# A change to a kernel

A Trainium2 kernel in Tile for eight cores. Each change is traced through the code before it is run; then its result is given, and at the end why.

## The inputs

From the reference program:

~~~python
kernel_name = 'mk_adaln_d2_jaxref_r8_f3b044'
~~~

The reference program's inputs, by name, type and shape, before any split over the cores:

~~~text
L0_attn_x: bfloat16 [32, 256, 128]
L0_attn_W_qkv: bfloat16 [384, 128]
L0_attn_b_qkv: bfloat16 [384]
L0_attn_W_out: bfloat16 [128, 128]
L0_attn_b_out: bfloat16 [128]
L0_ffn_Wr: bfloat16 [128, 8]
L0_ffn_W1: bfloat16 [8, 128, 512]
L0_ffn_W2: bfloat16 [8, 512, 128]
L0_c: bfloat16 [32, 128]
L0_wmod: bfloat16 [128, 768]
L1_attn_ln_scale: bfloat16 [128]
L1_attn_ln_bias: bfloat16 [128]
L1_attn_wq: bfloat16 [128, 128]
L1_attn_wk: bfloat16 [128, 128]
L1_attn_wv: bfloat16 [128, 128]
L1_ffn_rms_w: bfloat16 [128]
L1_ffn_gate_w: bfloat16 [8, 128]
L1_ffn_W1: bfloat16 [8, 128, 512]
L1_ffn_b1: bfloat16 [8, 512]
L1_ffn_W2: bfloat16 [8, 512, 128]
L1_ffn_b2: bfloat16 [8, 128]
L1_c: bfloat16 [32, 128]
L1_wmod: bfloat16 [128, 768]
~~~

## The kernel

This version passes the check below. Parts that the changes do not touch are left out, as marked.

~~~python
import math
import numpy as np
import concourse.bass as bass
from concourse.kernels.custom_comms.operand import DstId, remote_transfer
from concourse.libnrt import TRN2_NUM_CORES_PER_NODE, PhysicalAddress, logical_to_physical_core_id
from concourse.replica_groups import get_dma_mask_from_physical
from concourse import bass_isa, mybir
F32 = mybir.dt.float32
F16 = mybir.dt.float16
BF16 = mybir.dt.bfloat16
U32 = mybir.dt.uint32
ALU = mybir.AluOpType
ACT = mybir.ActivationFunctionType
AX = mybir.AxisListType
NSEQ = 4
SHIFT = 60.0
SC0 = 8 ** -0.5
SC1 = 128 ** -0.5
CORES = ("core_a", "core_b", "hbm")
def input_shard_spec():
    return {
        "L0_attn_x": (CORES, None, None),
        "L0_c": (CORES, None),
        "L1_c": (CORES, None),
    }
def _consts():
    slope = 2.0 ** (-0.5 * np.arange(16))
    ch = np.float16(slope * math.sqrt(8.0)).astype(np.float32)
# ... lines 29 to 42 left out
def kernel(tc, ins, outs):
# ... lines 44 to 48 left out
    qk_d = nc.inline_tensor(np.stack([qc_np, kc_np], 1).astype(f16), name="c_qk")
    diag_np = np.zeros((128, 16, 128), f16)
    diag_np[np.arange(128), :, np.arange(128)] = -ch
    diag_d = nc.inline_tensor(diag_np, name="c_diag")
    rel_d = nc.inline_tensor(rel_np.astype(f16), name="c_rel")
    iota_d = nc.inline_tensor(np.tile(np.arange(8, dtype=np.float32), (128, 1)), name="c_iota")
    from contextlib import ExitStack
    with ExitStack() as es:
        cst = es.enter_context(tc.tile_pool(name="cst", bufs=1))
        sb = es.enter_context(tc.tile_pool(name="sb", bufs=2))
        big = es.enter_context(tc.tile_pool(name="big", bufs=2))
        dram = es.enter_context(tc.tile_pool(name="dram", bufs=1, space=bass.MemoryType.DRAM))
        ps_s = es.enter_context(tc.tile_pool(name="ps_s", bufs=2, space=bass.MemoryType.PSUM))
        ps_w = es.enter_context(tc.tile_pool(name="ps_w", bufs=1, space=bass.MemoryType.PSUM))
        ps_f = es.enter_context(tc.tile_pool(name="ps_f", bufs=3, space=bass.MemoryType.PSUM))
        ps_o = es.enter_context(tc.tile_pool(name="ps_o", bufs=1, space=bass.MemoryType.PSUM))
        ps_y = es.enter_context(tc.tile_pool(name="ps_y", bufs=1, space=bass.MemoryType.PSUM))
        def work(dtype=F32, shape=(128, 512), pool=None):
            pool = pool or ps_w
            return pool.tile(list(shape), dtype, tag="w", name="w")
        def run(stages):
            live = [[b, i, g, n, b, e, 0] for i, (g, n, b, e) in enumerate(stages)]
            while live:
                one = min(live, key=lambda v: v[:2])
                _, _, g, n, b, e, k = one
                if next(g, "end") == "end":
                    live.remove(one)
                    continue
                one[6] = k + 1
                one[0] = min(b + (e - b) * (k + 1) / n, e - 1e-3)
        crow = cst.tile([8, 128], F32, name="crow")
        c_bf = cst.tile([8, 128], BF16, name="c_bf")
        nc.sync.dma_start(out=c_bf[0:4, :], in_=ins["L0_c"][:, :])
        nc.sync.dma_start(out=c_bf[4:8, :], in_=ins["L1_c"][:, :])
        eye32 = cst.tile([128, 128], F32, name="eye32")
        nc.scalar.dma_start(out=eye32[:], in_=eye_d[:, :])
        xbf = cst.tile([128, NSEQ, 2, 128], BF16, name="xbf")
        nc.sync.dma_start(out=xbf[:, 0], in_=ins["L0_attn_x"][0].rearrange("(j p) d -> p j d", p=128))
        wmod = cst.tile([128, 2, 768], BF16, name="wmod")
        nc.scalar.dma_start(out=wmod[:, 0], in_=ins["L0_wmod"][:, :])
        wq_raw = cst.tile([128, 4, 128], BF16, name="wq_raw")
        nc.sync.dma_start(out=wq_raw[:, 0:3], in_=ins["L0_attn_W_qkv"][:, :].rearrange("(c p) d -> p c d", p=128))
        bq_bc = cst.tile([128, 384], BF16, name="bq_bc")
        nc.scalar.dma_start(out=bq_bc[:], in_=ins["L0_attn_b_qkv"][:].partition_broadcast(128))
        nc.sync.dma_start(out=wq_raw[:, 3], in_=ins["L0_attn_W_out"][:, :])
        qkaug = [cst.tile([128, 2, 2, 512], F16, name=f"qkaug_{i}") for i in range(3)]
        nc.scalar.dma_start(out=qkaug[0][:], in_=qk_d[:, :, :, :])
        rel2 = cst.tile([128, 2, 128], F16, name="rel2")
        nc.sync.dma_start(out=rel2[:, 0], in_=rel_d[:, :])
        nc.sync.dma_start(out=rel2[:, 1], in_=rel_d[:, :])
        nc.sync.dma_start(out=xbf[:, 1:NSEQ], in_=ins["L0_attn_x"][1:NSEQ].rearrange("s (j p) d -> p (s j) d", p=128))
        diag = cst.tile([128, 16, 128], F16, name="diag")
        nc.scalar.dma_start(out=diag[:], in_=diag_d[:, :, :])
        bo_bc = cst.tile([128, 128], BF16, name="bo_bc")
        wr = cst.tile([128, 8], BF16, name="wr")
        iota8 = cst.tile([128, 8], F32, name="iota8")
        wff = [cst.tile([128, 8192], BF16, name=f"wff_{l}") for l in range(2)]
        w1 = [w[:, 0:4096].rearrange("p (e f) -> p e f", e=8) for w in wff]
        w2 = [w[:, 4096:8192].rearrange("p (e c d) -> p e c d", e=8, c=4) for w in wff]
        every = wff[0][:].rearrange("p (r s f) -> p r s f", r=8, s=NSEQ)
        wqkv1 = cst.tile([128, 3, 128], BF16, name="wqkv1")
        lnw_bc = cst.tile([128, 2, 128], BF16, name="lnw_bc")
        rmsw_bc = cst.tile([128, 128], BF16, name="rmsw_bc")
        gw_raw = cst.tile([128, 128], BF16, name="gw_raw")
        b1p = cst.tile([128, 512], BF16, name="b1p")
        b2p = cst.tile([128, 128], BF16, name="b2p")
        def load_ffn(l):
            for e in range(0, 8, 2):
                nc.sync.dma_start(out=w1[l][:, e:e + 2], in_=ins[f"L{l}_ffn_W1"][e:e + 2].rearrange("e d f -> d e f"))
                for ee in (e, e + 1):
                    nc.sync.dma_start(out=w2[l][:, ee], in_=ins[f"L{l}_ffn_W2"][ee].rearrange("(c p) d -> p c d", p=128))
        def load0():
            nc.sync.dma_start(out=bo_bc[:], in_=ins["L0_attn_b_out"][:].partition_broadcast(128))
            nc.sync.dma_start(out=wr[:], in_=ins["L0_ffn_Wr"][:, :])
            nc.sync.dma_start(out=iota8[:], in_=iota_d[:, :])
            nc.sync.dma_start(out=wmod[:, 1], in_=ins["L1_wmod"][:, :])
            load_ffn(0)
        def load1():
            for i, n in enumerate(("wq", "wk", "wv")):
                nc.sync.dma_start(out=wqkv1[:, i], in_=ins[f"L1_attn_{n}"][:, :])
# ... lines 129 to 138 left out
        qbd = [cst.tile([128, 16, 256], F16, name=f"qbd_{i}") for i in range(3)]
        nc.vector.memset(qbd[0][:].bitcast(U32), 0)
        epsv = cst.tile([128, 4], F32, name="epsv")
# ... lines 142 to 144 left out
        kxs = [cst.tile([128, 1], F16, name=f"kxs_{i}") for i in range(3)]
        for i in range(3):
            nc.vector.memset(kxs[i][:], 0.0)
        sc32 = cst.tile([128, 128], F32, name="sc32")
        nc.vector.memset(sc32[:], 0.0)
        vaug = [cst.tile([128, 2, 16, 9], F16, name=f"vaug_{i}") for i in range(3)]
# ... lines 151 to 154 left out
        maskpad = [cst.tile([128, 2, 128], F16, name=f"maskpad_{i}") for i in range(2)]
        nc.scalar.preload_act_table_set("natural_log_exp_and_others")
        def late_setup():
            nc.gpsimd.tensor_copy(out=qkaug[2][:], in_=qkaug[0][:])
            yield
            nc.gpsimd.memset(qbd[2][:], 0.0)
            yield
            for i in range(2):
                nc.gpsimd.memset(maskpad[i][:], 0.0)
            yield
        nc.vector.tensor_copy(out=crow[:], in_=c_bf[:])
        ce = cst.tile([8, 128], F32, name="ce")
        nc.scalar.activation(out=ce[:], in_=crow[:], func=ACT.Exp, scale=-1.0)
        nc.vector.tensor_scalar(out=ce[:], in0=ce[:], scalar1=1.0, scalar2=None, op0=ALU.add)
        nc.vector.reciprocal(out=ce[:], in_=ce[:])
        nc.vector.tensor_tensor(out=sc32[0:8, :], in0=crow[:], in1=ce[:], op=ALU.mult)
        eye16 = cst.tile([128, 128], F16, name="eye16")
        nc.vector.tensor_copy(out=eye16[:], in_=eye32[:])
        eyeb = cst.tile([128, 128], BF16, name="eyeb")
        nc.vector.tensor_copy(out=eyeb[:], in_=eye32[:])
        pt = work()
        nc.tensor.transpose(out=pt[:, 0:128], in_=sc32[:], identity=eye32[:])
        scT = cst.tile([128, 2, 8], F16, name="scT")
        scT32 = cst.tile([128, 8], F32, name="scT32")
        nc.vector.tensor_copy(out=scT32[:], in_=pt[:, 0:8])
        nc.vector.tensor_copy(out=scT[:, 0], in_=scT32[:])
        nc.vector.tensor_tensor(out=scT[:, 1], in0=scT32[:], in1=scT[:, 0], op=ALU.subtract)
        modT = cst.tile([128, 6, 4], F32, name="modT")
        gbc0 = cst.tile([128, NSEQ, 2, 128], F32, name="gbc0")
        mb1 = cst.tile([128, NSEQ, 6, 128], F32, name="mb1")
        pm = work(shape=(128, 6, 4))
        for j in range(6):
            for hl in range(2):
                nc.tensor.matmul(out=pm[:, j], lhsT=wmod[:, 0, 128 * j:128 * j + 128], rhs=scT[:, hl, 0:4], start=(hl == 0), stop=(hl == 1))
        nc.vector.tensor_copy(out=modT[:], in_=pm[:])
        for j in (1, 4):
            nc.vector.tensor_scalar(out=modT[:, j], in0=modT[:, j], scalar1=1.0, scalar2=None, op0=ALU.add)
        def mod_rows(l):
            mrow = sb.tile([4, 6, 128], F32, name="mrow", bufs=1)
            for hf in range(2):
                p = work(F32, (128, 384))
                for hl in range(2):
                    nc.tensor.matmul(out=p[:4], lhsT=scT[:, hl, 4 * l:4 * l + 4], rhs=wmod[:, l, 384 * hf:384 * hf + 384], start=(hl == 0), stop=(hl == 1))
                nc.vector.tensor_copy(out=mrow[:, 3 * hf:3 * hf + 3], in_=p[:4].rearrange("p (j d) -> p j d", j=3))
                yield
            gv = mrow[:, 2:6:3]
            sg = sb.tile([4, 2, 128], F32, name="sg", bufs=1)
            nc.vector.tensor_scalar(out=sg[:], in0=gv, scalar1=0.0, scalar2=0.5, op0=ALU.is_ge, op1=ALU.subtract)
            av = sb.tile([4, 2, 128], F32, name="av", bufs=1)
            nc.scalar.activation(out=av[:], in_=gv, func=ACT.Abs, scale=2.0)
            nc.vector.scalar_tensor_tensor(out=gv, in0=av[:], scalar=0.5, in1=sg[:], op0=ALU.max, op1=ALU.mult)
            yield
            dr = dram.tile([4, 768], F32, name=f"dr_{l}")
            if l == 1:
                nc.vector.tensor_scalar(out=mrow[:, 1:6:3], in0=mrow[:, 1:6:3], scalar1=1.0, scalar2=None, op0=ALU.add)
            nc.sync.dma_start(out=dr[:, :], in_=mrow[:].rearrange("p j d -> p (j d)"))
            yield
            if l == 0:
                for a in range(2):
                    nc.sync.dma_start(out=gbc0[:, :, a], in_=dr[:, 256 + 384 * a:384 + 384 * a].partition_broadcast(128))
            else:
                for s in range(NSEQ):
                    nc.sync.dma_start(out=mb1[:, s].rearrange("p j d -> p (j d)"), in_=dr[s, :].partition_broadcast(128))
            yield
        wT = cst.tile([128, 4, 128], BF16, name="wT")
        pw = work(BF16, (128, 4, 128))
        for i in range(4):
            nc.tensor.transpose(out=pw[:, i], in_=wq_raw[:, i], identity=eyeb[:])
        nc.vector.tensor_copy(out=wT[:], in_=pw[:])
        gwT = cst.tile([128, 8], BF16, name="gwT")
        xs = cst.tile([128, NSEQ, 2, 128], F32, name="xs")
        rinv_all = cst.tile([128, 2, NSEQ, 2, 16], F32, name="rinv_all")
        out_sb = cst.tile([128, NSEQ, 2, 128], BF16, name="out_sb")
        kTs = [cst.tile([128, 4, 256], F16, name=f"kT_{i}") for i in range(3)]
        xrs = [cst.tile([128, 2, 128], F32, name=f"xr_{i}") for i in range(3)]
        wos = [cst.tile([128, 128], F16, name=f"wo_{i}") for i in range(3)]
        ov = out[:, :, :].rearrange("(r s) (j p) d -> p r s j d", r=8, p=128)
        def send(cc, seqs):
            node = TRN2_NUM_CORES_PER_NODE
            phys = [[logical_to_physical_core_id(lg, nd, trn_type="TRN2") for lg in range(node)] for nd in range(4)]
            same = all(p == phys[0] for p in phys)
            for arm in tc.SwitchCoreId([mybir.EngineType.Pool], n=node if same else 4 * node):
# ... lines 237 to 240 left out
                if r == 0:
                    cc.wait_entry_barrier(synchronizes=[every])
                for s in seqs:
                    if r:
                        mask = get_dma_mask_from_physical(arm.pa.phys, dst)
                        cc.remote_dma_fused([remote_transfer(dst_ids=[DstId(rid=to.rid, pnc=to.pnc)], dma_engine_mask=mask, remote_sem=cc.sems[s].sem, src=out_sb[:, s].rearrange("p j d -> p (j d)"), dst=every[:, r, s])])
                    else:
                        n = sum(get_dma_mask_from_physical(phys[nd][lg + o], dst).bit_count() for o in range(1, 8))
                        cc.wait_inc(cc.sems[s], n, acquire=[every[:, :, s]])
        def store(seqs):
            for s in seqs:
                nc.sync.dma_start(out=ov[:, 0, s], in_=out_sb[:, s])
                for j in range(2):
                    nc.sync.dma_start(out=ov[:, 1:8, s, j], in_=every[:, 1:8, s, 128 * j:128 * j + 128])
        def norm(x, eps_col, dtype, name, t):
            st = sb.tile([128, 2, 6], F32, name=t + "st")
            mv = sb.tile([128, 2, 2], F32, name=t + "mv")
            for j in range(2):
                nc.vector.bn_stats(out=st[:, j], in_=x[:, j])
            for j in range(2):
                nc.vector.bn_aggr(out=mv[:, j], in_=st[:, j])
            rs = sb.tile([128, 2], F32, name=t + "rs")
            nc.scalar.activation(out=rs[:], in_=mv[:, :, 1], func=ACT.Ln, bias=epsv[:, eps_col:eps_col + 1], scale=1.0)
            nc.scalar.activation(out=rs[:], in_=rs[:], func=ACT.Exp, scale=-0.5)
            z = sb.tile([128, 2, 128], dtype, name=t + name, bufs=1 if t == "a" else 2)
            for j in range(2):
                nc.vector.tensor_scalar(out=z[:, j], in0=x[:, j], scalar1=mv[:, j, 0:1], scalar2=rs[:, j:j + 1], op0=ALU.subtract, op1=ALU.mult)
            return z
        def transp(z, dtype, pool):
            p = work(dtype, (128, 2, 128), pool)
            for j in range(2):
                nc.tensor.transpose(out=p[:, j], in_=z[:, j], identity=(eye32 if dtype == F32 else eye16)[:])
            return p
        def bc2(ap):
            return ap.unsqueeze(1).broadcast_to([128, 2, 128])
        def put_q(l, s):
            i = (4 * l + s) % 3
            aug = qkaug[i]
            pq = work(F16, (128, 4, 256))
            for g in range(4):
                for j in range(2):
                    nc.tensor.transpose(out=pq[:, g, 128 * j:128 * j + 128], in_=aug[:, 0, j, 128 * g:128 * g + 128], identity=eye16[:])
            qv = qbd[i][:].rearrange("p (g r) t -> p g r t", r=4)
            if l == 0 and s < 2:
                for r in range(4):
                    nc.vector.tensor_copy(out=qv[32 * r:32 * r + 32, :, r], in_=pq[32 * r:32 * r + 32])
            else:
                qT = sb.tile([128, 4, 256], F16, name="qT", bufs=1)
                nc.vector.tensor_copy(out=qT[:], in_=pq[:])
                for r in range(4):
                    nc.sync.dma_start(out=qv[32 * r:32 * r + 32, :, r], in_=qT[32 * r:32 * r + 32])
        def prep(l, s):
            x = xbf[:, s] if l == 0 else xs[:, s]
            i = (4 * l + s) % 3
            if l == 0:
                z = norm(x, 0, F16, "z16", "a")
                yield
                p = transp(z, F16, ps_w)
                hT = sb.tile([128, 256], F16, name="hT")
                nc.vector.tensor_scalar(out=hT[:].rearrange("p (j t) -> p j t", j=2), in0=p[:], scalar1=modT[:, 1, s:s + 1], scalar2=modT[:, 0, s:s + 1], op0=ALU.mult, op1=ALU.add)
                yield
                wqkv, bias = wT[:, 0:3].rearrange("p a d -> p (a d)"), bq_bc
            else:
                z = norm(x, 0, F32, "z32", "a")
                yield
                h = sb.tile([128, 2, 128], F32, name="ah", bufs=1)
# ... lines 307 to 311 left out
                xn = sb.tile([128, 2, 128], F32, name="axn", bufs=1)
                nc.gpsimd.tensor_tensor(out=xn[:], in0=z2[:], in1=bc2(lnw_bc[:, 0]), op=ALU.mult)
                xn16 = sb.tile([128, 2, 128], F16, name="xn16")
                nc.gpsimd.tensor_tensor(out=xn16[:], in0=xn[:], in1=bc2(lnw_bc[:, 1]), op=ALU.add)
                yield
                p = transp(xn16, F16, ps_w)
                hT = sb.tile([128, 256], F16, name="hT")
                nc.vector.tensor_copy(out=hT[:].rearrange("p (j t) -> p j t", j=2), in_=p[:])
                yield
                wqkv, bias = wqkv1[:].rearrange("p a d -> p (a d)"), None
            aug = qkaug[i]
            va = vaug[i]
            if l == 1 and s < 3:
                nc.gpsimd.memset(aug[:, 1].rearrange("p j (h c) -> p (j h) c", c=32)[:, :, 9:13], 0.0)
            for j in range(2):
                p = work(F32, (128, 384))
                nc.tensor.matmul(out=p[:], lhsT=hT[:, 128 * j:128 * j + 128], rhs=wqkv, start=True, stop=True)
                for a in range(3):
                    src = p[:, 128 * a:128 * a + 128].rearrange("p (h c) -> p h c", c=8)
                    if a < 2:
                        dst = aug[:, a, j].rearrange("p (h c) -> p h c", c=32)[:, :, 0:8]
                    else:
                        dst = va[:, j, :, 0:8]
# ... lines 335 to 339 left out
            sq = sb.tile([128, 2, 2, 16, 8], F32, name="sq", bufs=1)
            first = l == 0 and s == 0
            for a in (1, 0):
                for j in range(2):
                    v = aug[:, a, j].rearrange("p (h c) -> p h c", c=32)[:, :, 0:8]
                    (nc.vector if first and a == 1 else nc.gpsimd).tensor_tensor(out=sq[:, a, j], in0=v, in1=v, op=ALU.mult)
                yield
            n2 = sb.tile([128, 2, 2, 16], F32, name="n2")
            for a in (1, 0):
                nc.vector.tensor_reduce(out=n2[:, a], in_=sq[:, a], axis=AX.X, op=ALU.add)
            km = sb.tile([128, 16], F32, name="km")
            nc.vector.tensor_tensor(out=km[:], in0=n2[:, 1, 0], in1=n2[:, 1, 1], op=ALU.max)
            yield
            pm = work(F32, (128, 2, 128))
            nc.tensor.transpose(out=pm[:16, 0], in_=km[:], identity=eye32[:])
            kx = kxs[i]
            nc.vector.tensor_reduce(out=kx[:16], in_=pm[:16, 0], axis=AX.X, op=ALU.max)
            yield
            nc.tensor.matmul(out=pm[:, 1, 0:16], lhsT=kx[:].broadcast_to([128, 128]), rhs=eye16[:, 0:16], start=True, stop=True)
            kmx = pm[:, 1, 0:16]
            mm = sb.tile([128, 2, 16], F32, name="mm")
            nc.vector.tensor_tensor(out=mm[:], in0=n2[:, 0], in1=kmx.unsqueeze(1).broadcast_to([128, 2, 16]), op=ALU.mult)
            nc.vector.tensor_scalar(out=mm[:], in0=mm[:], scalar1=1e-12, scalar2=None, op0=ALU.max)
            yield
            nc.scalar.activation(out=mm[:], in_=mm[:], func=ACT.Ln)
            nc.scalar.activation(out=mm[:], in_=mm[:], func=ACT.Exp, scale=0.5)
            scl = SC0 if l == 0 else SC1
            nc.vector.tensor_scalar(out=aug[:, 0].rearrange("p j (h c) -> p j h c", c=32)[:, :, :, 8], in0=mm[:], scalar1=-1.0, scalar2=SHIFT / scl, op0=ALU.mult, op1=ALU.add)
            yield
            pk = work(F16, (128, 4, 256))
            for g in range(4):
                for j in range(2):
                    nc.tensor.transpose(out=pk[:, g, 128 * j:128 * j + 128], in_=aug[:, 1, j, 128 * g:128 * g + 128], identity=eye16[:])
            nc.vector.tensor_copy(out=kTs[i][:], in_=pk[:])
            yield
            put_q(l, s)
            yield
            if l == 0:
                nc.gpsimd.tensor_tensor(out=wos[i][:], in0=wT[:, 3], in1=gbc0[:, s, 0], op=ALU.mult)
                bo = sb.tile([128, 128], F32, name="bo")
                nc.gpsimd.tensor_tensor(out=bo[:], in0=bo_bc[:], in1=gbc0[:, s, 0], op=ALU.mult)
                nc.gpsimd.tensor_tensor(out=xrs[i][:], in0=x, in1=bc2(bo[:]), op=ALU.add)
            else:
                nc.gpsimd.tensor_tensor(out=xrs[i][:], in0=xn16[:], in1=bc2(mb1[:, s, 2]), op=ALU.mult)
                nc.gpsimd.tensor_tensor(out=xrs[i][:], in0=xrs[i][:], in1=x, op=ALU.add)
            yield
        def core(l, s):
            x = xs[:, s]
            i = (4 * l + s) % 3
            kT, qb, va = kTs[i], qbd[i], vaug[i]
            scl = SC0 if l == 0 else SC1
            po = ps_o.tile([128, 2, 16, 9], F32, name="po")
            for h in range(16):
                g = h // 4
                S = ps_s.tile([128, 2, 256], F32, name="S")
                nb = l == 0
                for kb in range(2):
                    nc.tensor.matmul(out=S[:, kb], lhsT=kT[:, g, 128 * kb:128 * kb + 128], rhs=qb[:, h], start=(kb == 0), stop=(kb == 1 and not nb), skip_group_check=True)
                if nb:
                    nc.tensor.matmul(out=S[:].rearrange("p a b -> p (a b)").rearrange("p (n f) -> p n f", f=128)[:, 0:4:3, :], lhsT=diag[:, h], rhs=rel2[:], start=False, stop=True, skip_group_check=True)
                P = big.tile([128, 2, 256], BF16, name="P", bufs=4)
                nc.scalar.activation(out=P[:], in_=S[:], func=ACT.Exp, scale=scl)
                for qi in range(2):
                    for kb in range(2):
                        nc.tensor.matmul(out=po[:, qi, h], lhsT=P[:, kb, 128 * qi:128 * qi + 128], rhs=va[:, kb, h], start=(kb == 0), stop=(kb == 1), skip_group_check=True)
                yield
            rv = rinv_all[:, l, s]
            nc.vector.reciprocal(out=rv, in_=po[:, :, :, 8])
            o = sb.tile([128, 2, 128], F16, name="o")
            for j in range(2):
                nc.vector.tensor_tensor(out=o[:, j].rearrange("p (h c) -> p h c", c=8), in0=po[:, j, :, 0:8], in1=rv[:, j].unsqueeze(2).broadcast_to([128, 16, 8]), op=ALU.mult)
            yield
            if l == 0:
                p = transp(o, F16, ps_w)
                oT = sb.tile([128, 2, 128], F16, name="oT")
                nc.vector.tensor_copy(out=oT[:], in_=p[:])
                yield
                p = work(F32, (128, 2, 128))
                for j in range(2):
                    nc.tensor.matmul(out=p[:, j], lhsT=oT[:, j], rhs=wos[i][:], start=True, stop=True)
                nc.vector.tensor_tensor(out=x, in0=p[:], in1=xrs[i][:], op=ALU.add)
            else:
                t = sb.tile([128, 2, 128], F32, name="at", bufs=1)
                nc.gpsimd.tensor_tensor(out=t[:], in0=o[:], in1=bc2(mb1[:, s, 2]), op=ALU.mult)
                nc.gpsimd.tensor_tensor(out=x, in0=xrs[i][:], in1=t[:], op=ALU.add)
            yield
        def router(h32, h16, w, lg):
            hlo = sb.tile([128, 256], F16, name="hlo")
            nc.gpsimd.tensor_tensor(out=hlo[:], in0=h32[:].rearrange("p j t -> p (j t)"), in1=h16[:], op=ALU.subtract)
            pl = work(F32, (128, 2, 8), ps_f)
            for j in range(2):
                nc.tensor.matmul(out=pl[:, j], lhsT=h16[:, 128 * j:128 * j + 128], rhs=w[:], start=True, stop=False)
                nc.tensor.matmul(out=pl[:, j], lhsT=hlo[:, 128 * j:128 * j + 128], rhs=w[:], start=False, stop=True)
            nc.vector.tensor_copy(out=lg[:], in_=pl[:])
        def diagonals(gate):
            dg = big.tile([128, 2, 8, 128], F16, name="dg")
            for e in range(8):
                for j in range(2):
                    nc.gpsimd.tensor_scalar(out=dg[:, j, e], in0=eye16[:], scalar1=gate[:, j, e:e + 1], scalar2=1.0, op0=ALU.mult, op1=ALU.mult)
            return dg
        def ffn0(s):
# ... lines 441 to 444 left out
            h32 = sb.tile([128, 2, 128], F32, name="h32")
            nc.vector.tensor_scalar(out=h32[:], in0=p[:], scalar1=modT[:, 4, s:s + 1], scalar2=modT[:, 3, s:s + 1], op0=ALU.mult, op1=ALU.add)
            yield
            h16 = sb.tile([128, 256], F16, name="h16")
            nc.scalar.copy(out=h16[:], in_=h32[:].rearrange("p j t -> p (j t)"))
            yield
            def route():
                lg = sb.tile([128, 2, 8], F32, name="lg")
                router(h32, h16, wr, lg)
                yield
                mx = sb.tile([128, 2, 8], F32, name="mx")
                ix = sb.tile([128, 2, 8], U32, name="ix")
# ... lines 457 to 460 left out
                ixf = sb.tile([128, 2, 2], F32, name="ixf")
                nc.vector.tensor_copy(out=ixf[:], in_=ix[:, :, 0:2])
                ww = sb.tile([128, 2, 2], F32, name="ww")
                dd = sb.tile([128, 2], F32, name="dd")
                nc.vector.tensor_tensor(out=dd[:], in0=mx[:, :, 1], in1=mx[:, :, 0], op=ALU.subtract)
                nc.scalar.activation(out=dd[:], in_=dd[:], func=ACT.Exp)
                sm = sb.tile([128, 2], F32, name="sm")
# ... lines 468 to 471 left out
                g1 = sb.tile([128, 2, 8], F32, name="g1")
                g2 = sb.tile([128, 2, 8], F32, name="g2")
                gate = sb.tile([128, 2, 8], F32, name="gate")
# ... lines 475 to 482 left out
            y = ps_y.tile([128, 2, 128], F32, name="y")
            ysb = []
            def combine(ep, first, last):
                for e in range(2):
                    for j in range(2):
                        nc.tensor.matmul(out=y[:, j], lhsT=dg[:, j, 2 * ep + e], rhs=ysb[ep][:, j, e], start=(first and e == 0 and j == 0), stop=last, skip_group_check=True)
            done = 0
            for ep in range(4):
                Y = work(F32, (128, 2, 2, 128), ps_f)
                for e1 in range(2):
                    e = 2 * ep + e1
                    for c2 in range(2):
                        zt = work(F32, (128, 2, 256), ps_f)
                        for cc in range(2):
                            c = c2 * 2 + cc
                            nc.tensor.matmul(out=zt[:, cc], lhsT=w1[0][:, e, 128 * c:128 * c + 128], rhs=h16[:], start=True, stop=True, skip_group_check=True)
                        hid = big.tile([128, 2, 256], F16, name="hid", bufs=4)
                        if c2 == 0:
                            nc.scalar.activation(out=hid[:], in_=zt[:], func=ACT.Relu)
                        else:
                            nc.vector.tensor_scalar(out=hid[:], in0=zt[:], scalar1=0.0, scalar2=None, op0=ALU.max)
                        for cc in range(2):
                            c = c2 * 2 + cc
                            for j in range(2):
                                nc.tensor.matmul(out=Y[:, j, e1], lhsT=hid[:, cc, 128 * j:128 * j + 128], rhs=w2[0][:, e, c], start=(e1 == 0 and c == 0 and j == 0), stop=(c == 3), skip_group_check=True)
                        yield
                        if dg is None:
                            dg = next(rt)
                ys = big.tile([128, 2, 2, 128], F16, name="ysb", bufs=4)
                nc.scalar.copy(out=ys[:], in_=Y[:])
                ysb.append(ys)
                yield
                while dg is not None and done < ep:
                    combine(done, done == 0, False)
                    done += 1
                    yield
            while done < 4:
                combine(done, done == 0, done == 3)
                done += 1
            t = sb.tile([128, 2, 128], F32, name="ft")
            nc.vector.tensor_tensor(out=t[:], in0=y[:], in1=bc2(gbc0[:, s, 1]), op=ALU.mult)
            nc.gpsimd.tensor_tensor(out=x, in0=x, in1=t[:], op=ALU.add)
            yield
        def gate_bc(gate, e0, h16, hg, on_act):
            p = work(F32, (128, 2, 256), ps_f)
            for e in range(2):
                for j in range(2):
                    nc.tensor.matmul(out=p[:, e, 128 * j:128 * j + 128], lhsT=gate[:, j, e0 + e:e0 + e + 1].broadcast_to([128, 128]), rhs=eye16[:], start=True, stop=True, skip_group_check=True)
            hb = h16[:].unsqueeze(1).broadcast_to([128, 2, 256])
            if on_act:
                gs = big.tile([128, 2, 256], F16, name="gsb")
                nc.scalar.copy(out=gs[:], in_=p[:])
                nc.vector.tensor_tensor(out=hg[:, e0:e0 + 2], in0=gs[:], in1=hb, op=ALU.mult)
            else:
                nc.vector.tensor_tensor(out=hg[:, e0:e0 + 2], in0=p[:], in1=hb, op=ALU.mult)
        def ffn1(s):
# ... lines 539 to 541 left out
            h = sb.tile([128, 2, 128], F32, name="fh", bufs=1)
# ... lines 543 to 545 left out
            sqh = sb.tile([128, 2, 128], F32, name="sqh", bufs=1)
            ms = sb.tile([128, 2], F32, name="ms")
# ... lines 548 to 552 left out
            xn = sb.tile([128, 2, 128], F32, name="fxn", bufs=1)
# ... lines 554 to 556 left out
            h32 = sb.tile([128, 2, 128], F32, name="h32")
            nc.vector.tensor_copy(out=h32[:], in_=p[:])
            yield
            h16 = sb.tile([128, 256], F16, name="h16")
            nc.scalar.copy(out=h16[:], in_=h32[:].rearrange("p j t -> p (j t)"))
            lg = sb.tile([128, 2, 8], F32, name="lg")
            router(h32, h16, gwT, lg)
            yield
            mx = sb.tile([128, 2, 8], F32, name="mx")
            ix = sb.tile([128, 2, 8], U32, name="ix")
# ... lines 567 to 569 left out
            ixf = sb.tile([128, 2], F32, name="ixf1")
# ... lines 571 to 578 left out
            mT = sb.tile([128, 256], F16, name="mT")
            nc.vector.tensor_copy(out=mT[:].rearrange("p (j t) -> p j t", j=2), in_=p[:])
            yield
            hg = big.tile([128, 8, 256], F16, name="hg", bufs=1)
# ... lines 583 to 585 left out
            mf = sb.tile([128, 2, 8], F32, name="mf")
            nc.vector.tensor_copy(out=mf[:], in_=mp[:, :, 0:8])
            dg = diagonals(mf)
            ex = sb.tile([128, 2, 8], F32, name="ex")
            nc.vector.tensor_tensor(out=ex[:], in0=lg[:], in1=mx[:, :, 0:1].broadcast_to([128, 2, 8]), op=ALU.subtract)
            nc.scalar.activation(out=ex[:], in_=ex[:], func=ACT.Exp)
            sco = sb.tile([128, 2], F32, name="sco")
# ... lines 593 to 595 left out
            hid = big.tile([128, 4, 256], F16, name="hid1", bufs=1)
            for c2 in range(2):
# ... lines 598 to 604 left out
                zc = big.tile([128, 2, 256], F16, name="zc")
                nc.vector.tensor_scalar(out=zc[:], in0=zt[:], scalar1=-40.0, scalar2=None, op0=ALU.max)
                ez = big.tile([128, 2, 256], F32, name="ez", bufs=1)
                nc.scalar.activation(out=ez[:], in_=zc[:], func=ACT.Exp, scale=-1.0)
                nc.scalar.activation(out=ez[:], in_=ez[:], func=ACT.Ln, bias=epsv[:, 2:3], scale=1.0)
                sg = big.tile([128, 2, 256], F16, name="sgm")
# ... lines 611 to 613 left out
            y = ps_y.tile([128, 2, 128], F32, name="y")
            for j in range(2):
                nc.tensor.matmul(out=y[:, j], lhsT=mT[:, 128 * j:128 * j + 128], rhs=b2p[:], start=(j == 0), stop=False, skip_group_check=True)
            for eh in range(2):
                for j in range(2):
                    Y = work(F32, (128, 4, 128), ps_f)
                    for c in range(4):
                        nc.tensor.matmul(out=Y[:], lhsT=hid[:, c, 128 * j:128 * j + 128], rhs=w2[1][:, 4 * eh:4 * eh + 4, c], start=(c == 0), stop=(c == 3))
                    ys = big.tile([128, 4, 128], F16, name="ysb", bufs=4)
                    nc.scalar.copy(out=ys[:], in_=Y[:])
                    yield
                    for e in range(4):
                        nc.tensor.matmul(out=y[:, j], lhsT=dg[:, j, 4 * eh + e], rhs=ys[:, e], start=False, stop=(eh == 1 and e == 3), skip_group_check=True)
                    yield
            t = sb.tile([128, 2, 128], F32, name="ft")
# ... lines 629 to 631 left out
            yield
        def setup1():
            p = work(BF16, (128, 128))
            nc.tensor.transpose(out=p[:], in_=gw_raw[:], identity=eyeb[:])
            nc.vector.tensor_copy(out=gwT[:], in_=p[:, 0:8])
            yield
        def loads():
            load0()
            yield
            load1()
            yield
        units = [(l, s) for l in range(2) for s in range(NSEQ)]
        def ffn(u):
            l, s = units[u]
            return ffn1(s) if l else ffn0(s)
        stages = [(mod_rows(0), 4, -2.4, -1.6), (loads(), 2, -1.5, -1.0), (late_setup(), 7, -1.4, 1.0), (mod_rows(1), 4, -1.0, 0.5), (setup1(), 1, 1.4, 1.5)]
        begin = [-2.5, -1.3, 0.2, 1.2, 2.55, 3.55, 4.55, 5.55]
        end = [-0.3, -0.1, 1.9, 2.9, 3.95, 4.95, 5.95, 6.95]
        for u in range(8):
            stages.append((prep(*units[u]), 14, begin[u], end[u]))
            stages.append((core(*units[u]), 18, u, u + 1))
            if u < 7:
                stages.append((ffn(u), 26, u + 1, u + 2.5 if u < 6 else 8))
        run(stages)
        cc = es.enter_context(tc.collective(replica_groups=[list(range(8))], shared_outs=[every], sems=NSEQ))
# ... lines 657 to 662 left out
~~~

## The check

Each version is built for the chip and then run in the instruction-level simulator with its race detector on. The run must end, and the outputs must be finite and agree with the reference within bounds. A version can fail by a data race, a semaphore race, a deadlock, NaN or inf, wrong values, a read of memory that it has not written, or a refusal by the build. The simulator fills memory that was never written with NaN and refuses most reads of bytes that still belong to an earlier tile. Tile gives a tile its slot at its first write; tiles of one tag take their slots in the order in which the code first writes them, while other ready work may be reordered; a deadlock over slots is found when the kernel is built. The race detector takes semaphore waits and drains, with what follows from them, as order. Queue order serves between TensorE's matmuls and transposes, except in the row-tile case below; on another engine it does not order a compute instruction's write after an earlier compute instruction's read, whatever the distance. It also counts as data races, when nothing orders them, two engines on one PSUM bank and 32-partition quadrant, reads included; two matmuls from different row tiles of one tiling mode into one bank and quadrant; and two Pool instructions in which different Q7 cores both read or both write the same 16 partitions, the cores being counted from each operand's start partition. A wait on an engine's compute instruction covers its earlier compute instructions. Most reads of SBUF or PSUM bytes last written under another tensor's name are refused, padding included.

## Change 1, to the kernel above

~~~diff
--- before.py
+++ after.py
@@ -60,8 +60,9 @@
         dram = es.enter_context(tc.tile_pool(name="dram", bufs=1, space=bass.MemoryType.DRAM))
         ps_s = es.enter_context(tc.tile_pool(name="ps_s", bufs=2, space=bass.MemoryType.PSUM))
         ps_w = es.enter_context(tc.tile_pool(name="ps_w", bufs=1, space=bass.MemoryType.PSUM))
-        ps_f = es.enter_context(tc.tile_pool(name="ps_f", bufs=3, space=bass.MemoryType.PSUM))
+        ps_f = es.enter_context(tc.tile_pool(name="ps_f", bufs=2, space=bass.MemoryType.PSUM))
         ps_o = es.enter_context(tc.tile_pool(name="ps_o", bufs=1, space=bass.MemoryType.PSUM))
+        ps_Y = es.enter_context(tc.tile_pool(name="ps_Y", bufs=1, space=bass.MemoryType.PSUM))
         ps_y = es.enter_context(tc.tile_pool(name="ps_y", bufs=1, space=bass.MemoryType.PSUM))
         def work(dtype=F32, shape=(128, 512), pool=None):
             pool = pool or ps_w
@@ -78,27 +79,26 @@
                 one[0] = min(b + (e - b) * (k + 1) / n, e - 1e-3)
         crow = cst.tile([8, 128], F32, name="crow")
         c_bf = cst.tile([8, 128], BF16, name="c_bf")
+        eye32 = cst.tile([128, 128], F32, name="eye32")
+        xbf = cst.tile([128, NSEQ, 2, 128], BF16, name="xbf")
+        wmod = cst.tile([128, 2, 768], BF16, name="wmod")
+        wq_raw = cst.tile([128, 4, 128], BF16, name="wq_raw")
+        bq_bc = cst.tile([128, 384], BF16, name="bq_bc")
+        qkaug = [cst.tile([128, 2, 2, 512], F16, name=f"qkaug_{i}") for i in range(3)]
+        rel2 = cst.tile([128, 2, 128], F16, name="rel2")
+        diag = cst.tile([128, 16, 128], F16, name="diag")
         nc.sync.dma_start(out=c_bf[0:4, :], in_=ins["L0_c"][:, :])
-        nc.sync.dma_start(out=c_bf[4:8, :], in_=ins["L1_c"][:, :])
-        eye32 = cst.tile([128, 128], F32, name="eye32")
+        nc.scalar.dma_start(out=c_bf[4:8, :], in_=ins["L1_c"][:, :])
+        nc.sync.dma_start(out=xbf[:], in_=ins["L0_attn_x"][:].rearrange("s (j p) d -> p (s j) d", p=128))
         nc.scalar.dma_start(out=eye32[:], in_=eye_d[:, :])
-        xbf = cst.tile([128, NSEQ, 2, 128], BF16, name="xbf")
-        nc.sync.dma_start(out=xbf[:, 0], in_=ins["L0_attn_x"][0].rearrange("(j p) d -> p j d", p=128))
-        wmod = cst.tile([128, 2, 768], BF16, name="wmod")
+        nc.sync.dma_start(out=wq_raw[:, 0:3], in_=ins["L0_attn_W_qkv"][:, :].rearrange("(c p) d -> p c d", p=128))
         nc.scalar.dma_start(out=wmod[:, 0], in_=ins["L0_wmod"][:, :])
-        wq_raw = cst.tile([128, 4, 128], BF16, name="wq_raw")
-        nc.sync.dma_start(out=wq_raw[:, 0:3], in_=ins["L0_attn_W_qkv"][:, :].rearrange("(c p) d -> p c d", p=128))
-        bq_bc = cst.tile([128, 384], BF16, name="bq_bc")
-        nc.scalar.dma_start(out=bq_bc[:], in_=ins["L0_attn_b_qkv"][:].partition_broadcast(128))
+        nc.sync.dma_start(out=qkaug[0][:], in_=qk_d[:, :, :, :])
+        nc.sync.dma_start(out=bq_bc[:], in_=ins["L0_attn_b_qkv"][:].partition_broadcast(128))
+        for a in range(2):
+            nc.sync.dma_start(out=rel2[:, a], in_=rel_d[:, :])
+        nc.sync.dma_start(out=diag[:], in_=diag_d[:, :, :])
         nc.sync.dma_start(out=wq_raw[:, 3], in_=ins["L0_attn_W_out"][:, :])
-        qkaug = [cst.tile([128, 2, 2, 512], F16, name=f"qkaug_{i}") for i in range(3)]
-        nc.scalar.dma_start(out=qkaug[0][:], in_=qk_d[:, :, :, :])
-        rel2 = cst.tile([128, 2, 128], F16, name="rel2")
-        nc.sync.dma_start(out=rel2[:, 0], in_=rel_d[:, :])
-        nc.sync.dma_start(out=rel2[:, 1], in_=rel_d[:, :])
-        nc.sync.dma_start(out=xbf[:, 1:NSEQ], in_=ins["L0_attn_x"][1:NSEQ].rearrange("s (j p) d -> p (s j) d", p=128))
-        diag = cst.tile([128, 16, 128], F16, name="diag")
-        nc.scalar.dma_start(out=diag[:], in_=diag_d[:, :, :])
         bo_bc = cst.tile([128, 128], BF16, name="bo_bc")
         wr = cst.tile([128, 8], BF16, name="wr")
         iota8 = cst.tile([128, 8], F32, name="iota8")
@@ -172,7 +172,7 @@
         nc.vector.tensor_copy(out=eye16[:], in_=eye32[:])
         eyeb = cst.tile([128, 128], BF16, name="eyeb")
         nc.vector.tensor_copy(out=eyeb[:], in_=eye32[:])
-        pt = work()
+        pt = work(pool=ps_f)
         nc.tensor.transpose(out=pt[:, 0:128], in_=sc32[:], identity=eye32[:])
         scT = cst.tile([128, 2, 8], F16, name="scT")
         scT32 = cst.tile([128, 8], F32, name="scT32")
@@ -182,7 +182,7 @@
         modT = cst.tile([128, 6, 4], F32, name="modT")
         gbc0 = cst.tile([128, NSEQ, 2, 128], F32, name="gbc0")
         mb1 = cst.tile([128, NSEQ, 6, 128], F32, name="mb1")
-        pm = work(shape=(128, 6, 4))
+        pm = work(shape=(128, 6, 4), pool=ps_f)
         for j in range(6):
             for hl in range(2):
                 nc.tensor.matmul(out=pm[:, j], lhsT=wmod[:, 0, 128 * j:128 * j + 128], rhs=scT[:, hl, 0:4], start=(hl == 0), stop=(hl == 1))
@@ -192,7 +192,7 @@
         def mod_rows(l):
             mrow = sb.tile([4, 6, 128], F32, name="mrow", bufs=1)
             for hf in range(2):
-                p = work(F32, (128, 384))
+                p = work(F32, (128, 384), ps_Y)
                 for hl in range(2):
                     nc.tensor.matmul(out=p[:4], lhsT=scT[:, hl, 4 * l:4 * l + 4], rhs=wmod[:, l, 384 * hf:384 * hf + 384], start=(hl == 0), stop=(hl == 1))
                 nc.vector.tensor_copy(out=mrow[:, 3 * hf:3 * hf + 3], in_=p[:4].rearrange("p (j d) -> p j d", j=3))
@@ -217,7 +217,7 @@
                     nc.sync.dma_start(out=mb1[:, s].rearrange("p j d -> p (j d)"), in_=dr[s, :].partition_broadcast(128))
             yield
         wT = cst.tile([128, 4, 128], BF16, name="wT")
-        pw = work(BF16, (128, 4, 128))
+        pw = work(BF16, (128, 4, 128), ps_w)
         for i in range(4):
             nc.tensor.transpose(out=pw[:, i], in_=wq_raw[:, i], identity=eyeb[:])
         nc.vector.tensor_copy(out=wT[:], in_=pw[:])
@@ -273,29 +273,30 @@
             return p
         def bc2(ap):
             return ap.unsqueeze(1).broadcast_to([128, 2, 128])
-        def put_q(l, s):
+        def put_q(l, s, pool):
             i = (4 * l + s) % 3
             aug = qkaug[i]
-            pq = work(F16, (128, 4, 256))
+            pq = work(F16, (128, 4, 256), pool)
             for g in range(4):
                 for j in range(2):
                     nc.tensor.transpose(out=pq[:, g, 128 * j:128 * j + 128], in_=aug[:, 0, j, 128 * g:128 * g + 128], identity=eye16[:])
             qv = qbd[i][:].rearrange("p (g r) t -> p g r t", r=4)
             if l == 0 and s < 2:
                 for r in range(4):
-                    nc.vector.tensor_copy(out=qv[32 * r:32 * r + 32, :, r], in_=pq[32 * r:32 * r + 32])
+                    (nc.vector.tensor_copy if r % 2 == 0 else nc.scalar.copy)(out=qv[32 * r:32 * r + 32, :, r], in_=pq[32 * r:32 * r + 32])
             else:
                 qT = sb.tile([128, 4, 256], F16, name="qT", bufs=1)
                 nc.vector.tensor_copy(out=qT[:], in_=pq[:])
                 for r in range(4):
                     nc.sync.dma_start(out=qv[32 * r:32 * r + 32, :, r], in_=qT[32 * r:32 * r + 32])
         def prep(l, s):
+            pool = ps_f if l == 0 and s == 1 else ps_w
             x = xbf[:, s] if l == 0 else xs[:, s]
             i = (4 * l + s) % 3
             if l == 0:
                 z = norm(x, 0, F16, "z16", "a")
                 yield
-                p = transp(z, F16, ps_w)
+                p = transp(z, F16, pool)
                 hT = sb.tile([128, 256], F16, name="hT")
                 nc.vector.tensor_scalar(out=hT[:].rearrange("p (j t) -> p j t", j=2), in0=p[:], scalar1=modT[:, 1, s:s + 1], scalar2=modT[:, 0, s:s + 1], op0=ALU.mult, op1=ALU.add)
                 yield
@@ -314,7 +315,7 @@
                 xn16 = sb.tile([128, 2, 128], F16, name="xn16")
                 nc.gpsimd.tensor_tensor(out=xn16[:], in0=xn[:], in1=bc2(lnw_bc[:, 1]), op=ALU.add)
                 yield
-                p = transp(xn16, F16, ps_w)
+                p = transp(xn16, F16, pool)
                 hT = sb.tile([128, 256], F16, name="hT")
                 nc.vector.tensor_copy(out=hT[:].rearrange("p (j t) -> p j t", j=2), in_=p[:])
                 yield
@@ -324,7 +325,7 @@
             if l == 1 and s < 3:
                 nc.gpsimd.memset(aug[:, 1].rearrange("p j (h c) -> p (j h) c", c=32)[:, :, 9:13], 0.0)
             for j in range(2):
-                p = work(F32, (128, 384))
+                p = work(F32, (128, 384), pool)
                 nc.tensor.matmul(out=p[:], lhsT=hT[:, 128 * j:128 * j + 128], rhs=wqkv, start=True, stop=True)
                 for a in range(3):
                     src = p[:, 128 * a:128 * a + 128].rearrange("p (h c) -> p h c", c=8)
@@ -344,13 +345,19 @@
                     v = aug[:, a, j].rearrange("p (h c) -> p h c", c=32)[:, :, 0:8]
                     (nc.vector if first and a == 1 else nc.gpsimd).tensor_tensor(out=sq[:, a, j], in0=v, in1=v, op=ALU.mult)
                 yield
+            pk = work(F16, (128, 4, 256), pool)
+            for g in range(4):
+                for j in range(2):
+                    nc.tensor.transpose(out=pk[:, g, 128 * j:128 * j + 128], in_=aug[:, 1, j, 128 * g:128 * g + 128], identity=eye16[:])
+            (nc.scalar.copy if first else nc.vector.tensor_copy)(out=kTs[i][:], in_=pk[:])
+            yield
             n2 = sb.tile([128, 2, 2, 16], F32, name="n2")
             for a in (1, 0):
                 nc.vector.tensor_reduce(out=n2[:, a], in_=sq[:, a], axis=AX.X, op=ALU.add)
             km = sb.tile([128, 16], F32, name="km")
             nc.vector.tensor_tensor(out=km[:], in0=n2[:, 1, 0], in1=n2[:, 1, 1], op=ALU.max)
             yield
-            pm = work(F32, (128, 2, 128))
+            pm = work(F32, (128, 2, 128), pool)
             nc.tensor.transpose(out=pm[:16, 0], in_=km[:], identity=eye32[:])
             kx = kxs[i]
             nc.vector.tensor_reduce(out=kx[:16], in_=pm[:16, 0], axis=AX.X, op=ALU.max)
@@ -366,20 +373,9 @@
             scl = SC0 if l == 0 else SC1
             nc.vector.tensor_scalar(out=aug[:, 0].rearrange("p j (h c) -> p j h c", c=32)[:, :, :, 8], in0=mm[:], scalar1=-1.0, scalar2=SHIFT / scl, op0=ALU.mult, op1=ALU.add)
             yield
-            pk = work(F16, (128, 4, 256))
-            for g in range(4):
-                for j in range(2):
-                    nc.tensor.transpose(out=pk[:, g, 128 * j:128 * j + 128], in_=aug[:, 1, j, 128 * g:128 * g + 128], identity=eye16[:])
-            nc.vector.tensor_copy(out=kTs[i][:], in_=pk[:])
-            yield
-            put_q(l, s)
-            yield
-            if l == 0:
-                nc.gpsimd.tensor_tensor(out=wos[i][:], in0=wT[:, 3], in1=gbc0[:, s, 0], op=ALU.mult)
-                bo = sb.tile([128, 128], F32, name="bo")
-                nc.gpsimd.tensor_tensor(out=bo[:], in0=bo_bc[:], in1=gbc0[:, s, 0], op=ALU.mult)
-                nc.gpsimd.tensor_tensor(out=xrs[i][:], in0=x, in1=bc2(bo[:]), op=ALU.add)
-            else:
+            put_q(l, s, pool)
+            yield
+            if l == 1:
                 nc.gpsimd.tensor_tensor(out=xrs[i][:], in0=xn16[:], in1=bc2(mb1[:, s, 2]), op=ALU.mult)
                 nc.gpsimd.tensor_tensor(out=xrs[i][:], in0=xrs[i][:], in1=x, op=ALU.add)
             yield
@@ -389,7 +385,7 @@
             kT, qb, va = kTs[i], qbd[i], vaug[i]
             scl = SC0 if l == 0 else SC1
             po = ps_o.tile([128, 2, 16, 9], F32, name="po")
-            for h in range(16):
+            def scores(h):
                 g = h // 4
                 S = ps_s.tile([128, 2, 256], F32, name="S")
                 nb = l == 0
@@ -399,9 +395,20 @@
                     nc.tensor.matmul(out=S[:].rearrange("p a b -> p (a b)").rearrange("p (n f) -> p n f", f=128)[:, 0:4:3, :], lhsT=diag[:, h], rhs=rel2[:], start=False, stop=True, skip_group_check=True)
                 P = big.tile([128, 2, 256], BF16, name="P", bufs=4)
                 nc.scalar.activation(out=P[:], in_=S[:], func=ACT.Exp, scale=scl)
+                return P
+            P = scores(0)
+            yield
+            if l == 0:
+                nc.gpsimd.tensor_tensor(out=wos[i][:], in0=wT[:, 3], in1=gbc0[:, s, 0], op=ALU.mult)
+                bo = sb.tile([128, 128], F32, name="bo")
+                nc.gpsimd.tensor_tensor(out=bo[:], in0=bo_bc[:], in1=gbc0[:, s, 0], op=ALU.mult)
+                nc.gpsimd.tensor_tensor(out=xrs[i][:], in0=xbf[:, s], in1=bc2(bo[:]), op=ALU.add)
+            for h in range(16):
+                nxt = scores(h + 1) if h < 15 else None
                 for qi in range(2):
                     for kb in range(2):
                         nc.tensor.matmul(out=po[:, qi, h], lhsT=P[:, kb, 128 * qi:128 * qi + 128], rhs=va[:, kb, h], start=(kb == 0), stop=(kb == 1), skip_group_check=True)
+                P = nxt
                 yield
             rv = rinv_all[:, l, s]
             nc.vector.reciprocal(out=rv, in_=po[:, :, :, 8])
@@ -487,35 +494,44 @@
                     for j in range(2):
                         nc.tensor.matmul(out=y[:, j], lhsT=dg[:, j, 2 * ep + e], rhs=ysb[ep][:, j, e], start=(first and e == 0 and j == 0), stop=last, skip_group_check=True)
             done = 0
-            for ep in range(4):
-                Y = work(F32, (128, 2, 2, 128), ps_f)
-                for e1 in range(2):
-                    e = 2 * ep + e1
-                    for c2 in range(2):
-                        zt = work(F32, (128, 2, 256), ps_f)
-                        for cc in range(2):
-                            c = c2 * 2 + cc
-                            nc.tensor.matmul(out=zt[:, cc], lhsT=w1[0][:, e, 128 * c:128 * c + 128], rhs=h16[:], start=True, stop=True, skip_group_check=True)
-                        hid = big.tile([128, 2, 256], F16, name="hid", bufs=4)
-                        if c2 == 0:
-                            nc.scalar.activation(out=hid[:], in_=zt[:], func=ACT.Relu)
-                        else:
-                            nc.vector.tensor_scalar(out=hid[:], in0=zt[:], scalar1=0.0, scalar2=None, op0=ALU.max)
-                        for cc in range(2):
-                            c = c2 * 2 + cc
-                            for j in range(2):
-                                nc.tensor.matmul(out=Y[:, j, e1], lhsT=hid[:, cc, 128 * j:128 * j + 128], rhs=w2[0][:, e, c], start=(e1 == 0 and c == 0 and j == 0), stop=(c == 3), skip_group_check=True)
+            Ys = []
+            def up(k):
+                e, c2 = k // 2, k % 2
+                zt = work(F32, (128, 2, 256), ps_f)
+                for cc in range(2):
+                    c = c2 * 2 + cc
+                    nc.tensor.matmul(out=zt[:, cc], lhsT=w1[0][:, e, 128 * c:128 * c + 128], rhs=h16[:], start=True, stop=True, skip_group_check=True)
+                hid = big.tile([128, 2, 256], F16, name="hid", bufs=4)
+                if c2 == 0:
+                    nc.scalar.activation(out=hid[:], in_=zt[:], func=ACT.Relu)
+                else:
+                    nc.vector.tensor_scalar(out=hid[:], in0=zt[:], scalar1=0.0, scalar2=None, op0=ALU.max)
+                return hid
+            hid = up(0)
+            yield
+            for k in range(16):
+                nxt = up(k + 1) if k < 15 else None
+                e, c2 = k // 2, k % 2
+                ep, e1 = e // 2, e % 2
+                if k % 4 == 0:
+                    Y = work(F32, (128, 2, 2, 128), ps_Y)
+                for cc in range(2):
+                    c = c2 * 2 + cc
+                    for j in range(2):
+                        nc.tensor.matmul(out=Y[:, j, e1], lhsT=hid[:, cc, 128 * j:128 * j + 128], rhs=w2[0][:, e, c], start=(e1 == 0 and c == 0 and j == 0), stop=(c == 3), skip_group_check=True)
+                hid = nxt
+                yield
+                if dg is None:
+                    dg = next(rt)
+                if k % 4 == 3:
+                    ys = big.tile([128, 2, 2, 128], F16, name="ysb", bufs=4)
+                    nc.scalar.copy(out=ys[:], in_=Y[:])
+                    ysb.append(ys)
+                    yield
+                    while dg is not None and done < ep:
+                        combine(done, done == 0, False)
+                        done += 1
                         yield
-                        if dg is None:
-                            dg = next(rt)
-                ys = big.tile([128, 2, 2, 128], F16, name="ysb", bufs=4)
-                nc.scalar.copy(out=ys[:], in_=Y[:])
-                ysb.append(ys)
-                yield
-                while dg is not None and done < ep:
-                    combine(done, done == 0, False)
-                    done += 1
-                    yield
             while done < 4:
                 combine(done, done == 0, done == 3)
                 done += 1
@@ -616,7 +632,7 @@
                 nc.tensor.matmul(out=y[:, j], lhsT=mT[:, 128 * j:128 * j + 128], rhs=b2p[:], start=(j == 0), stop=False, skip_group_check=True)
             for eh in range(2):
                 for j in range(2):
-                    Y = work(F32, (128, 4, 128), ps_f)
+                    Y = work(F32, (128, 4, 128), ps_Y if j == 0 else ps_f)
                     for c in range(4):
                         nc.tensor.matmul(out=Y[:], lhsT=hid[:, c, 128 * j:128 * j + 128], rhs=w2[1][:, 4 * eh:4 * eh + 4, c], start=(c == 0), stop=(c == 3))
                     ys = big.tile([128, 4, 128], F16, name="ysb", bufs=4)
@@ -644,9 +660,9 @@
         def ffn(u):
             l, s = units[u]
             return ffn1(s) if l else ffn0(s)
-        stages = [(mod_rows(0), 4, -2.4, -1.6), (loads(), 2, -1.5, -1.0), (late_setup(), 7, -1.4, 1.0), (mod_rows(1), 4, -1.0, 0.5), (setup1(), 1, 1.4, 1.5)]
+        stages = [(loads(), 2, -1.6, -1.5), (mod_rows(0), 4, -0.9, -0.4), (late_setup(), 6, -1.0, 0.5), (mod_rows(1), 4, 0.0, 0.8), (setup1(), 1, 1.4, 1.5)]
         begin = [-2.5, -1.3, 0.2, 1.2, 2.55, 3.55, 4.55, 5.55]
-        end = [-0.3, -0.1, 1.9, 2.9, 3.95, 4.95, 5.95, 6.95]
+        end = [-1.0, -0.1, 0.9, 1.9, 3.1, 4.1, 5.1, 6.1]
         for u in range(8):
             stages.append((prep(*units[u]), 14, begin[u], end[u]))
             stages.append((core(*units[u]), 18, u, u + 1))
~~~

### Trace

**1. Inventory, in diff order.**
- Pools: `ps_f` 3→2 banks, new `ps_Y` with 1.
- Prologue: tiles declared earlier; DMAs respread over sync/scalar; `xbf` is one DMA.
- `pt`, `pm` go to `ps_f`; the `mod_rows` `p` goes to `ps_Y`; `pw` names `ps_w`.
- `put_q`: takes a pool; VectorE and ScalarE alternate on quadrants of `pq`.
- `prep`: `ps_f` for unit (0,1); `pk`/`kTs` move ahead of `n2`; the `wos`, `bo`, `xrs` block leaves for l=0.
- `core`: scores run one head ahead; the removed block reappears after `scores(0)`.
- `ffn0`: `up(k+1)` precedes the Y matmuls of k; Y sits in `ps_Y`.
- `ffn1`: Y alternates `ps_Y`/`ps_f`.
- Stage times change.

**2. PSUM space.** Banks: `ps_s` 2, `ps_w` 1, `ps_f` 2, `ps_o` 1, `ps_Y` 1, `ps_y` 1, which makes 8. The Trainium skill gives 8 banks of 2 KiB. The largest tiles are `(128, 4, 256)` F16 at 2048 bytes and `S` at 512 fp32, one bank each; `po` is 2·16·9·4 = 1152 bytes. The sum is exactly full. SBUF tiles are the same set and sizes.

**3. Prologue DMAs.** `xbf[:]` is [128,4,2,128] and the source view is [128,8,128]. The old line paired [128,3,2,128] with [128,6,128] in the same way. The s step is 256·128 and the j step 128·128 elements, so (s j) merges into one dimension and the order matches: element 2s+j lands at `xbf[:, s, j]`. `rel2`, `diag` and `qkaug[0]` are each still completely written before any use in program order. `c_bf[4:8]` from the scalar queue is tracked by Tile like any DMA.

**4. Who writes before the first read, by stage key.** `loads()` runs at -1.6 and -1.55, so `bo_bc`, `wr` and `wmod[:,1]` are traced early. `mod_rows(0)` has five yields over nominal 4: keys -0.9, -0.775, -0.65, -0.525, then -0.401. The `gbc0` DMA is in the fourth trip, -0.525. Does anything read `gbc0` earlier? `prep(0,0)` now runs from -2.5 to -1.0, but its `gbc0` lines are gone; the reader is the second trip of `core(0,0)`, key 1/18. That is later. `mod_rows(1)` starts at 0.0, and `mb1` is first read by `prep(1,0)` from 2.55.

**5. late_setup.** `qkaug[2]` is copied at -1.0, `qbd[2]` cleared at -0.75, `maskpad` at -0.5. `prep(0,2)` starts at 0.2. By -1.0 `prep(0,0)` has been traced completely (clamp at -1.001), so the copy now also carries unit 0's column 8 of q. Would that stale value survive? `prep(0,2)` writes columns 0:8 itself, and `[:, :, :, 8], in0=mm[:]` rewrites column 8 before `put_q`. Nothing stale reaches `pq`.

**6. pk moved.** It reads `aug[:, 1]`. Between the old and the new place the only write to `aug` is `aug[:, 0]...8`, the other half. So `kTs` has the same contents. `first` is defined above its new use. ScalarE reading F16 PSUM and writing F16 SBUF is legal: the Trainium skill's PSUM table allows reads of any dtype.

**7. put_q on two engines.** r=0 and 2 go to VectorE on partitions 0–31 and 64–95, r=1 and 3 to ScalarE on 32–63 and 96–127. All share one bank, but never one quadrant, and the skill's PSUM page measures different quadrants of one bank as clean. Outputs are disjoint partitions of `qbd[i]`. The next tile in the slot of `pq` waits for the release, which depends on all four readers.

**8. The moved wos/bo/xrs block.** `in0=xbf[:, s]` replaces `x`; in `core`, `x` is `xs[:, s]`, not yet written, so the substitution matters and is right. For l=0 the block runs at key s+1/18 and its readers are at the end of the same generator. For l=1, `prep(1,0)` has i=1 and writes `xrs[1]` after 2.55; `core(0,1)` read it before 2. `prep(1,1)`: i=2, from 3.55, against `core(0,2)` before 3. `prep(1,2)`: i=0, from 4.55, against `core(0,3)` before 4. No overwrite comes before its reader. The Pool operands all start at partition 0, so each Q7 core stays in its own 16 partitions, and Tile adds the semaphores.

**9. core pipelining.** Trip h=0: `scores(0)`, yield, `scores(1)`, PV of head 0. Middle h=7: `scores(8)` then PV 7. Last h=15: `nxt` is None, PV 15. Live: 2 S, 2 P of 4. `po` is one slot; 20 yields over nominal 18 clamp at u+0.999, so a core's `po` reads are traced before the next core's first write. No cycle is seen here, since the slots that `scores(h+1)` takes, S and P, are released by earlier heads.

**10. ffn0 arithmetic.** k=0: e=0, c2=0, first matmul e1=0, c=0, j=0 has `start`, clearing the bank's bits; the others overwrite, then add. k=2: e1=1 begins with clear bits, no start. k=3: Y complete, copied. k=15: ep=3, `up` not called. Sixteen `next(rt)` chances, as before. `Ys` is unused.

**11. Slots with two ffn0 overlapping.** ffn(u) spans 1.5, so unit A's tail meets unit B's head, with one `ps_Y` slot. Trip spacing is 1.5/26, so B lags A by 17.33 trips. The start lines are partly left out; assuming three yields before `up(0)`, A's k=12 is trip 21 and B's k=0 is trip 4, at 21.33. Does B's blocked Y starve A through `hid` (4) or `ps_f` (2)? Order of hid: A13, B1, A14, B2, A15, B3. When A15 is wanted, B0, B1, B2 and A14 are held; A14's matmuls into the open Y are ready and free it. After A15, Y_A is copied and released and B proceeds. If B's group opened first, equal pace gives B its third `up` before A's fourth hid, so again the opener finishes. No cycle is found.

**12. ysb and y.** A's copy of group 3 is traced before B's first `ysb`; A's earlier ones are freed by `combine`, whose `y` slot A holds. B's `combine` comes after A's end. In `ffn1` each `Y` is copied at once, so `ps_Y` and `ps_f` drain on their own; `zt` there lies partly in left-out lines and is not judged. `prep(0,1)` leaves `ps_f` by -0.1, before ffn starts at 1.

**13. xs ordering.** ffn(0) clamps below 2.5 and `prep(1,0)` starts at 2.55; the same 0.05 gap holds for 3.55, 4.55 and 5.55.

**14. Weighing.** No read before its write, no shared quadrant and no changed number was found. The riskiest new access is the single `ps_Y` slot shared by overlapping ffn stages; it is closed by `hid` having `bufs=4` with equal pacing, and by the copy `nc.scalar.copy(out=ys[:], in_=Y[:])` depending on the group that holds the slot and on a free `ysb` slot (step 12). A pass is forecast, with a slot deadlock as the remaining doubt.

Verdict before the run: it passes the check (chance of passing: 80 in 100).

### Result

The version passed the check.

## Why change 1 passed

A near version read memory that it had not written, or went out of bounds:

~~~text
concourse.bass_interp.WorkerFailure: Worker process crashed during simulation: 1 (exit code 1), 2 (exit code 1), 3 (exit code 1), 4 (exit code 1), 5 (exit code 1), 6 (exit code 1), 7 (exit code 1), 8 (exit code 1)
Worker 1 raised RuntimeError: Attempt to read data for sbuf tensor gbc0_203 (id: 48) accessed memory that's uninitialized
(The other workers' errors are in this exception's `raised`, and on stderr.)
~~~

From that version to this one:

~~~diff
--- before.py
+++ after.py
@@ -376,10 +376,5 @@
             put_q(l, s, pool)
             yield
-            if l == 0:
-                nc.gpsimd.tensor_tensor(out=wos[i][:], in0=wT[:, 3], in1=gbc0[:, s, 0], op=ALU.mult)
-                bo = sb.tile([128, 128], F32, name="bo")
-                nc.gpsimd.tensor_tensor(out=bo[:], in0=bo_bc[:], in1=gbc0[:, s, 0], op=ALU.mult)
-                nc.gpsimd.tensor_tensor(out=xrs[i][:], in0=x, in1=bc2(bo[:]), op=ALU.add)
-            else:
+            if l == 1:
                 nc.gpsimd.tensor_tensor(out=xrs[i][:], in0=xn16[:], in1=bc2(mb1[:, s, 2]), op=ALU.mult)
                 nc.gpsimd.tensor_tensor(out=xrs[i][:], in0=xrs[i][:], in1=x, op=ALU.add)
@@ -404,4 +399,9 @@
             P = scores(0)
             yield
+            if l == 0:
+                nc.gpsimd.tensor_tensor(out=wos[i][:], in0=wT[:, 3], in1=gbc0[:, s, 0], op=ALU.mult)
+                bo = sb.tile([128, 128], F32, name="bo")
+                nc.gpsimd.tensor_tensor(out=bo[:], in0=bo_bc[:], in1=gbc0[:, s, 0], op=ALU.mult)
+                nc.gpsimd.tensor_tensor(out=xrs[i][:], in0=xbf[:, s], in1=bc2(bo[:]), op=ALU.add)
             for h in range(16):
                 nxt = scores(h + 1) if h < 15 else None
~~~

Tile takes dependencies in the order in which the code is traced, so a tile must be written before a read in that order. The message agrees with this rule.

The change moves `mod_rows(0)` to start at -0.9, while `prep(0,0)` runs from -2.5 with its keys capped at -1.001. The only write of `gbc0` is the DMA in `mod_rows(0)` after its fourth yield, in the fifth trip at key -0.401. In the near version the l=0 lines `in1=gbc0[:, s, 0]` stood at the tail of `prep`. For unit (0,0) that tail comes before any write of `gbc0`.

The near run's message names `gbc0_203` as read while uninitialized. It does not name the instruction. The `wos` or `bo` product of `prep(0,0)` is the likely reader.

This version moves the block into `core`, after `P = scores(0)` and its yield. For unit (0,0) it runs at key 1/18, after -0.401, so the read depends on the DMA. `in0=xbf[:, s]` replaces `x`, because in `core` the name `x` is `xs[:, s]`, which that generator writes only at its end.

In the kernel before the change, `mod_rows(0)` ran from -2.4 to -1.6, ahead of the tail of `prep(0,0)`, whose span ended at -0.3.

On a chip. No chip run of this version is shown, and a pass in the simulator leaves that open.

The trace in hindsight. Step 4 decided it: it asked whether anything reads `gbc0` too early and closed that with the moved block. One of its facts is false: "The `gbc0` DMA is in the fourth trip, -0.525". The fourth trip writes `dr`; the `gbc0` DMA is in the fifth, at -0.401, still before 1/18.

Step 9's "20 yields" holds for l=0; l=1 has 19, with the same clamp.

Step 14 named the `ps_Y` slot as the riskiest access and left `gbc0` out, the access on which the near version broke. Step 11 assumed three yields in partly left-out lines; the pass shows that no slot deadlock was found in the build. Step 12 left `zt` of `ffn1` unjudged.

To carry over. When stages of a key-ordered generator schedule are moved, recompute the trip key of the only write of each shared tile, yield by yield, and of its first reader. A block moved to another generator must also have its names checked there, as `x` here.
